# A change to a kernel

A Trainium2 kernel in raw Bass. Each change is traced through the code before it is run; then its result is given, and at the end why.

## The inputs

From the reference program:

~~~python
kernel_name = 'mk_dlrm_tower_d1_rec_r8_75e179'
~~~

The reference program's inputs, by name, type and shape:

~~~text
dense_ctx: float32 [2048, 16]
ids: int32 [2048, 40]
tbl_0: float32 [12500, 32]
tbl_1: float32 [125000, 32]
tbl_2: float32 [1000, 32]
tbl_3: float32 [1000, 32]
tbl_4: float32 [1250, 32]
tbl_5: float32 [1250, 32]
tbl_6: float32 [125000, 32]
tbl_7: float32 [1250, 32]
tbl_8: float32 [1250, 32]
tbl_9: float32 [1250, 32]
tbl_10: float32 [1250, 32]
tbl_11: float32 [12500, 32]
tbl_12: float32 [1000, 32]
tbl_13: float32 [1250, 32]
tbl_14: float32 [125000, 32]
tbl_15: float32 [1250, 32]
tbl_16: float32 [1250, 32]
tbl_17: float32 [1000, 32]
tbl_18: float32 [1250, 32]
tbl_19: float32 [1000, 32]
tbl_20: float32 [12500, 32]
tbl_21: float32 [12500, 32]
tbl_22: float32 [125000, 32]
tbl_23: float32 [12500, 32]
tbl_24: float32 [1000, 32]
tbl_25: float32 [1250, 32]
tbl_26: float32 [1250, 32]
tbl_27: float32 [125000, 32]
tbl_28: float32 [125000, 32]
tbl_29: float32 [12500, 32]
tbl_30: float32 [125000, 32]
tbl_31: float32 [1250, 32]
tbl_32: float32 [1000, 32]
tbl_33: float32 [1000, 32]
tbl_34: float32 [1000, 32]
tbl_35: float32 [1000, 32]
tbl_36: float32 [1000, 32]
tbl_37: float32 [1000, 32]
tbl_38: float32 [1000, 32]
tbl_39: float32 [1000, 32]
W_top1: float32 [32, 512]
b_top1: float32 [512]
W_top2: float32 [512, 256]
b_top2: float32 [256]
W_top3: float32 [256, 1]
L0_rec_W: float32 [780, 32, 32]
L0_rec_dense_w: float32 [780, 16]
L0_rec_dense_b: float32 [16]
L0_rec_gamma: float32 [16]
L0_rec_beta: float32 [16]
~~~

## The kernel

This version passes the check below.

~~~python
import concourse.bass as bass
import concourse.mybir as mybir
from concourse.alu_op_type import AluOpType as ALU
from contextlib import ExitStack
F32 = mybir.dt.float32
I32 = mybir.dt.int32
BF16 = mybir.dt.bfloat16
FP16 = mybir.dt.float16
ACT = mybir.ActivationFunctionType
AX = mybir.AxisListType
FIELDS, EMB, DENSE, BATCH = 40, 32, 16, 2048
LN_EPS = 1e-3
SLOTS = 4
GROUPS = FIELDS // SLOTS
CB = 512
BT = CB // 128
CHUNKS = BATCH // CB
HID1, HID2 = 512, 256
M1, M2 = HID1 // 128, HID2 // 128
ROW = SLOTS * EMB
PICK_P = 125
PICKED = ((2, 3, 12, 17), (19, 24, 32, 33), (34, 35, 36, 37), (38, 39, 4, 5))
PG = len(PICKED)
GATHERED = (7, 8, 9, 10, 13, 15, 16, 18, 25, 26, 31, 0, 11, 20, 21, 23, 29, 1, 6, 14, 22, 27, 28, 30)
FIELD_AT = [f for g in PICKED for f in g] + list(GATHERED)
PICK_V = [[10 if f in (4, 5) else 8 for f in g] for g in PICKED]
V_AT = [[sum(v[:r]) for r in range(SLOTS)] for v in PICK_V]
V_SUM = [sum(v) for v in PICK_V]
STAGE_AT = [sum(V_SUM[:g]) * EMB for g in range(PG + 1)]
PARTS = 3
PAIRS = []
for _s in range(GROUPS):
    PAIRS += [("full", _s, _q) for _q in range(_s)]
    if _s % 2:
        PAIRS.append(("diag", _s - 1, _s))
NP = len(PAIRS)
NH = 2 * NP
FIRST = [min(n for n, p in enumerate(PAIRS) if s in p[1:]) for s in range(GROUPS)]
DIAG = (((0, 1), (0, 2), (0, 3)), ((2, 1), (3, 2), (1, 3)))
W_START = [SLOTS * EMB * sum(1 if p[0] == "full" else 4 for p in PAIRS[:n]) for n in range(NP + 1)]
W_COLS = W_START[-1]
W_CUTS = [0] + [W_START[FIRST[s]] for s in (2, 4, 6, 8)] + [W_COLS]
T_RING = 3
U_RING = 6
X_RING = 12
X_COLS = 16
HOT_LEAD = 2
HOT_RING = 4
STAGE_SLOT = 3
assert STAGE_AT[-1] <= (X_RING - STAGE_SLOT) * BT * ROW
COLS_AT = {3: 4, 4: 5, 9: 6, 14: 7, 25: 8, 30: 9}
PICK_AT = {5: (0, 0), 6: (0, 1), 7: (0, 2), 8: (0, 3), 10: (1, 0), 11: (1, 1), 12: (1, 2), 13: (1, 3),
           26: (2, 0), 27: (2, 1), 28: (2, 2), 29: (2, 3), 31: (3, 0), 32: (3, 1), 33: (3, 2), 34: (3, 3), 35: (3, 4)}
PIECES = list(PICK_AT.values())
def piece_blocks(g, k):
    return [v for v in (2 * k, 2 * k + 1) if v < max(PICK_V[g])]
MLP_KINDS = [("rows", 0), ("turn", 0)] + [("layer1", m) for m in range(M1)] + [("layer2", m) for m in range(M2)] \
    + [("layer3", 0)]
MLP_STEPS = len(MLP_KINDS)
MLP_PLACES = ((2,), (15,), (16,), (17,), (18,), (19,), (20, 21, 22, 23), (36, 37, 38, 39), (41, 42))
MLP_NEEDS = {"turn": 0, "layer1": 1, "layer2": 1 + M1, "layer3": MLP_STEPS - 2}
LN_OPS, ROOT_OP = 10, 5
LN_AT = {3 + n + (1 if n > ROOT_OP else 0): n for n in range(LN_OPS)}
ROOT_AT = 3 + ROOT_OP + 1
def block_no(c, g, v):
    at = [(gg, vv) for gg, k in PIECES for vv in piece_blocks(gg, k)]
    return c * len(at) + at.index((g, v))
BLOCKS = sum(len(piece_blocks(*piece)) for piece in PIECES)
def by_vector(c, v):
    return c == 0 or v % 2 == 0
def hots_made(c, g, v, vector):
    n = block_no(c, g, v) + 1
    first = min(n, BLOCKS)
    rest = [by_vector(1, vv) for gg, k in PIECES for vv in piece_blocks(gg, k)]
    later = sum(rest[i % BLOCKS] == vector for i in range(max(n - BLOCKS, 0)))
    return (first if vector else 0) + later
def side_uses():
    out = [("pick", 0, g) for g in range(PG)]
    for c in range(CHUNKS):
        for p in range(NP):
            if c > 0:
                out += [("mlp", c - 1, n) for n, places in enumerate(MLP_PLACES) if places[0] == p]
            if p in COLS_AT:
                out.append(("cols", c, COLS_AT[p]))
            if c + 1 < CHUNKS and p in PICK_AT and PICK_AT[p][1] == 0:
                out.append(("pick", c + 1, PICK_AT[p][0]))
    return out
SIDE = side_uses()
def tower(nc, ids, pick_ids, wide_scratch, iota, dense_ctx, tables, w_pairs, dense_w, dense_b, gamma, beta, eye, group_sum,
          w1, b1, w2, b2, w3, out):
    ctx = ExitStack()
    with ctx:
        def sb(name, shape, dt=F32):
            return ctx.enter_context(nc.sbuf_tensor(name, shape, dt))
        def sem(name):
            return ctx.enter_context(nc.semaphore(name))
        index = sb("index", [128, CHUNKS * len(GATHERED) * BT], I32)
        x_rows = sb("x_rows", [128, X_RING, BT, ROW])
        x_cols = sb("x_cols", [128, X_COLS, CB])
        w_sb = sb("w_sb", [128, W_COLS])
        parts = [sb(f"parts{g}", [PICK_P, PARTS, V_SUM[g] * EMB], BF16) for g in range(PG)]
        wide = sb("wide", [PICK_P, 2, SLOTS, CB], FP16)
        hot = sb("hot", [PICK_P, HOT_RING, SLOTS, CB], BF16)
        iota_sb = sb("iota_sb", [PICK_P, 2, 18])
        dw = sb("dw", [128, NH * 2, DENSE])
        u = sb("u", [128, U_RING, 2, CB])
        ident = sb("ident", [128, 128])
        gsum = sb("gsum", [128, DENSE])
        ones = sb("ones", [1, 128])
        db_row = sb("db_row", [1, DENSE])
        gamma_b = sb("gamma_b", [128, DENSE])
        beta_b = sb("beta_b", [128, DENSE])
        w1_sb = sb("w1_sb", [2 * DENSE, HID1])
        w2_sb = sb("w2_sb", [128, M1, HID2])
        w3_sb = sb("w3_sb", [128, M2])
        b1_sb = sb("b1_sb", [128, M1])
        b2_sb = sb("b2_sb", [128, M2])
        h_sums = sb("h_sums", [128, CB])
        h_rows = sb("h_rows", [128, BT, DENSE])
        ln_sum = sb("ln_sum", [128, BT])
        ln_mean = sb("ln_mean", [128, BT])
        ln_cent = sb("ln_cent", [128, BT, DENSE])
        ln_sq = sb("ln_sq", [128, BT, DENSE])
        ln_var = sb("ln_var", [128, BT])
        ln_ve = sb("ln_ve", [128, BT])
        ln_root = sb("ln_root", [128, BT])
        ln_rstd = sb("ln_rstd", [128, BT])
        ln_z = sb("ln_z", [128, BT, DENSE])
        ln_g = sb("ln_g", [128, BT, DENSE])
        z_rows = sb("z_rows", [128, BT, 2 * DENSE])
        z_cols = sb("z_cols", [2 * DENSE, CB])
        hid1 = sb("hid1", [128, M1, CB])
        hid2 = sb("hid2", [128, M2, CB])
        y_row = sb("y_row", [1, CB])
        stage = x_rows[0:PICK_P, STAGE_SLOT:, :, :].rearrange("p a b n -> p (a b n)")
        tables_sb = [stage[:, STAGE_AT[g]:STAGE_AT[g + 1]] for g in range(PG)]
        t_ps = ctx.enter_context(nc.psum_tensor("t_ps", [128, T_RING, 2, CB], F32))
        side_ps = ctx.enter_context(nc.psum_tensor("side_ps", [128, CB], F32))
        h_ps = ctx.enter_context(nc.psum_tensor("h_ps", [128, CB], F32))
        def last_ps(n):
            return t_ps[:, n // 2 % T_RING, n % 2, :]
        index_in = [sem(f"index_in{i}") for i in range(2)]
        gathered = [[sem(f"gathered{i}_{s}") for s in range(PG, GROUPS)] for i in range(2)]
        ids_cast, iota_in = sem("ids_cast"), sem("iota_in")
        table_in = [sem(f"table_in{g}") for g in range(PG)]
        wide_in = [sem(f"wide_in{i}") for i in range(2)]
        part_high, part_rest, part_mid, part_low = sem("part_high"), sem("part_rest"), sem("part_mid"), sem("part_low")
        hot_dve, hot_square, hot_act, hot_used = sem("hot_dve"), sem("hot_square"), sem("hot_act"), sem("hot_used")
        pick_ok = sem("pick_ok")
        ident_in, dw_in, small_in = sem("ident_in"), sem("dw_in"), sem("small_in")
        w_in = [sem(f"w_in{i}") for i in range(len(W_CUTS) - 1)]
        dense_in, y_out = sem("dense_in"), sem("y_out")
        cols_tp, cols_ok = sem("cols_tp"), sem("cols_ok")
        t_ok, u_ok, summed = sem("t_ok"), sem("u_ok"), sem("summed")
        h_out, memset_ok = sem("h_out"), sem("memset_ok")
        mlp_mm, mlp_act, ln_op, root = sem("mlp_mm"), sem("mlp_act"), sem("ln_op"), sem("root")
        block = ctx.enter_context(nc.Block())
        small = [(gsum[:, :], group_sum), (db_row[:, :], dense_b), (gamma_b[:, :], gamma.to_broadcast([128, DENSE])),
                 (beta_b[:, :], beta.to_broadcast([128, DENSE])), (w1_sb[:, :], w1),
                 (w2_sb[:, :, :], w2.rearrange("(k p) n -> p k n", p=128)),
                 (w3_sb[:, :], w3), (b1_sb[:, :], b1), (b2_sb[:, :], b2)]
        def half_no(c, p, half):
            return c * NH + 2 * p + half + 1
        def pair_no(c, p):
            return c * NP + p + 1
        def group_no(c, s):
            return c * PG + s + 1 if s < PG else c * (GROUPS - PG) + s - PG + 1
        def group_ok(s):
            return pick_ok if s < PG else cols_ok
        def mlp_no(c, n):
            return c * MLP_STEPS + n + 1
        def x_of(c, s):
            return (c * GROUPS + s) % X_COLS
        def ring_of(c, s):
            return (group_no(c, s) - 1) % X_RING
        @block.gpsimd
        def _(pool):
            pool.dma_start(wide_scratch, pick_ids).then_inc(ids_cast, 16)
            for c in range(CHUNKS):
                for s in range(PG, GROUPS):
                    if (c, s) == (0, PG):
                        pool.wait_ge(index_in[0], 16)
                    if (c, s) == (0, PG + 2):
                        pool.wait_ge(index_in[1], 16)
                    if (c, s) == (0, PG + STAGE_SLOT):
                        pool.wait_ge(part_low, PG)
                    if group_no(c, s) > X_RING:
                        pool.wait_ge(cols_tp, group_no(c, s) - X_RING)
                    for r in range(SLOTS):
                        for bt in range(BT):
                            n = ((group_no(c, s) - 1) * SLOTS + r) * BT + bt
                            pool.indirect_dma_start(
                                x_rows[:, ring_of(c, s), bt, r * EMB:(r + 1) * EMB], None, tables[FIELD_AT[SLOTS * s + r]],
                                bass.IndirectOffsetOnAxis(ap=index[:, n:n + 1], axis=0),
                            ).then_inc(gathered[c % 2][s - PG], 16)
        @block.sync
        def _(sp):
            def load_wide(c, g):
                n = c * PG + g
                if n >= 2:
                    cc, gg = divmod(n - 2, PG)
                    last = max(PICK_V[gg]) - 1
                    sp.wait_ge(hot_dve, hots_made(cc, gg, last, True))
                    if cc > 0:
                        sp.wait_ge(hot_act, hots_made(cc, gg, last, False))
                src = wide_scratch[SLOTS * g:SLOTS * (g + 1), c * CB:(c + 1) * CB]
                sp.dma_start(wide[:, n % 2, :, :], src.unsqueeze(0).to_broadcast([PICK_P, SLOTS, CB])).then_inc(wide_in[n % 2], 16)
            first = 2 * SLOTS * BT
            sp.dma_start(index[:, 0:first], ids[:, 0:first]).then_inc(index_in[0], 16)
            for g in range(PG):
                for r in range(SLOTS):
                    at = V_AT[g][r] * EMB
                    sp.dma_start(tables_sb[g][:, at:at + PICK_V[g][r] * EMB],
                                 tables[PICKED[g][r]].rearrange("(p v) e -> p (v e)", p=PICK_P)).then_inc(table_in[g], 16)
                if g == 0:
                    sp.dma_start(iota_sb[:, :, :], iota).then_inc(iota_in, 16)
                    sp.wait_ge(ids_cast, 16)
                    load_wide(0, 0)
                    load_wide(0, 1)
            sp.dma_start(ident[:, :], eye).then_inc(ident_in, 16)
            sp.dma_start(w_sb[:, W_CUTS[0]:W_CUTS[1]], w_pairs[:, W_CUTS[0]:W_CUTS[1]]).then_inc(w_in[0], 16)
            for k in range(SLOTS):
                sp.dma_start(dw[k * EMB:(k + 1) * EMB, :, :],
                             dense_w[k:k + 1].to_broadcast([EMB, NH * 2, DENSE])).then_inc(dw_in, 16)
            sp.dma_start(index[:, first:], ids[:, first:]).then_inc(index_in[1], 16)
            load_wide(0, 2)
            load_wide(0, 3)
            for i in range(1, len(W_CUTS) - 1):
                sp.dma_start(w_sb[:, W_CUTS[i]:W_CUTS[i + 1]], w_pairs[:, W_CUTS[i]:W_CUTS[i + 1]]).then_inc(w_in[i], 16)
            for dst, src in small:
                sp.dma_start(dst, src).then_inc(small_in, 16)
            for c in range(1, CHUNKS):
                for g in range(PG):
                    load_wide(c, g)
        @block.scalar
        def _(act):
            def cols_out(c, s):
                if s < PG:
                    act.wait_ge(hot_used, block_no(c, s, max(PICK_V[s]) - 1) + 1)
                else:
                    act.wait_ge(cols_tp, group_no(c, s))
                if c * GROUPS + s >= X_COLS:
                    act.wait_ge(u_ok, half_no((c * GROUPS + s - X_COLS) // GROUPS, NP - 1, 1))
                nc.scalar.activation(x_cols[:, x_of(c, s), :], side_ps[:, :], ACT.Copy).then_inc(group_ok(s), 1)
            def split_high(g):
                act.wait_ge(table_in[g], 16 * SLOTS)
                nc.scalar.activation(parts[g][:, 0, :], tables_sb[g], ACT.Copy).then_inc(part_high, 1)
            def split_mid(g):
                act.wait_ge(part_rest, g + 1)
                nc.scalar.activation(parts[g][:, 1, :], tables_sb[g], ACT.Copy).then_inc(part_mid, 1)
            def hots(c, g, v):
                n = block_no(c, g, v)
                if v <= 1:
                    act.wait_ge(wide_in[(c * PG + g) % 2], 16 * ((c * PG + g) // 2 + 1))
                if n >= HOT_RING:
                    act.wait_ge(hot_used, n - HOT_RING + 1)
                for half in (0, 1):
                    if v >= PICK_V[g][2 * half]:
                        continue
                    column = v + (8 if PICK_V[g][2 * half] == 10 else 0)
                    op = nc.scalar.activation(hot[:, n % HOT_RING, 2 * half:2 * half + 2, :],
                                              wide[:, (c * PG + g) % 2, 2 * half:2 * half + 2, :], ACT.Square,
                                              bias=iota_sb[:, 1, column:column + 1])
                op.then_inc(hot_square, 1)
                act.wait_ge(hot_square, hots_made(c, g, v, False))
                used = slice(0 if v < PICK_V[g][0] else 2, SLOTS)
                nc.scalar.activation(hot[:, n % HOT_RING, used, :], hot[:, n % HOT_RING, used, :], ACT.Relu,
                                     bias=1.0, scale=-1.0).then_inc(hot_act, 1)
            def sums_out(c):
                act.wait_ge(summed, pair_no(c, NP - 1))
                if c >= 1:
                    act.wait_ge(mlp_mm, mlp_no(c - 1, 0))
                nc.scalar.activation(h_sums[:, :], h_ps[:, :], ACT.Copy).then_inc(h_out, 1)
            def load_dense(c):
                if c >= 1:
                    act.wait_ge(mlp_mm, mlp_no(c - 1, 1))
                act.dma_start(z_rows[:, :, DENSE:2 * DENSE], dense_ctx[c].rearrange("(b p) n -> p b n", p=128))\
                   .then_inc(dense_in, 16)
            def norm_root(c):
                act.wait_ge(ln_op, c * LN_OPS + ROOT_OP + 1)
                nc.scalar.activation(ln_root[:, :], ln_ve[:, :], ACT.Sqrt).then_inc(root, 1)
            def mlp_step(c, n, ps):
                kind, m = MLP_KINDS[n]
                act.wait_ge(mlp_mm, mlp_no(c, n))
                if kind == "rows":
                    op = nc.scalar.activation(h_rows[:, :, :], ps[:, 0:BT * DENSE]
                                              .rearrange("p (b d) -> p b d", d=DENSE), ACT.Copy)
                elif kind == "turn":
                    op = nc.scalar.activation(z_cols[:, :], ps[0:2 * DENSE, :], ACT.Copy)
                elif kind == "layer1":
                    op = nc.scalar.activation(hid1[:, m, :], ps, ACT.Relu, bias=b1_sb[:, m:m + 1])
                elif kind == "layer2":
                    op = nc.scalar.activation(hid2[:, m, :], ps, ACT.Relu, bias=b2_sb[:, m:m + 1])
                else:
                    if c >= 1:
                        act.wait_ge(y_out, 16 * c)
                    op = nc.scalar.activation(y_row[:, :], ps[0:1, :], ACT.Copy)
                op.then_inc(mlp_act, 1)
                if kind == "layer3":
                    act.wait_ge(mlp_act, mlp_no(c, n))
                    act.dma_start(out[c:c + 1, :], y_row[:, :]).then_inc(y_out, 16)
            act.wait_ge(iota_in, 16)
            for g in range(PG):
                split_high(g)
                split_mid(g)
                if g >= 1:
                    cols_out(0, g - 1)
            cols_out(0, PG - 1)
            for c in range(CHUNKS):
                for p in range(NP):
                    if c > 0:
                        if p == 1:
                            act.wait_ge(small_in, 16 * len(small))
                            sums_out(c - 1)
                            load_dense(c - 1)
                        if p == ROOT_AT:
                            norm_root(c - 1)
                        for n, places in enumerate(MLP_PLACES):
                            if p == places[-1]:
                                mlp_step(c - 1, n, side_ps[:, :])
                    if p in COLS_AT:
                        cols_out(c, COLS_AT[p])
                    if c + 1 < CHUNKS:
                        if p in PICK_AT and PICK_AT[p] == (PICK_AT[p][0], (max(PICK_V[PICK_AT[p][0]]) - 1) // 2):
                            cols_out(c + 1, PICK_AT[p][0])
                        if p + HOT_LEAD in PICK_AT:
                            g, k = PICK_AT[p + HOT_LEAD]
                            for v in piece_blocks(g, k):
                                if not by_vector(c + 1, v):
                                    hots(c + 1, g, v)
            sums_out(CHUNKS - 1)
            load_dense(CHUNKS - 1)
            for n in range(MLP_STEPS):
                mlp_step(CHUNKS - 1, n, last_ps(n))
                if n == 0:
                    norm_root(CHUNKS - 1)
            act.wait_ge(y_out, 16 * CHUNKS)
        @block.vector
        def _(dve):
            def multiply(c, p, half):
                kind, a, b = PAIRS[p]
                n = half_no(c, p, half) - 1
                dve.wait_ge(t_ok, n + 1)
                if p == 0 or max(a, b) > max(PAIRS[p - 1][1:]):
                    dve.wait_ge(group_ok(max(a, b)), group_no(c, max(a, b)))
                if n >= U_RING:
                    dve.wait_ge(summed, (n - U_RING) // 2 + 1)
                g = x_of(c, b if kind == "full" or half else a)
                nc.vector.tensor_tensor(u[:, n % U_RING], t_ps[:, n % T_RING],
                                        x_cols[:, g:g + 1, :].to_broadcast([128, 2, CB]), ALU.mult).then_inc(u_ok, 1)
            def over_rows(ap):
                return ap.unsqueeze(1).to_broadcast([128, BT, DENSE])
            def over_dense(ap):
                return ap.unsqueeze(2).to_broadcast([128, BT, DENSE])
            def norm_op(c, n):
                if n == 0:
                    dve.wait_ge(mlp_act, mlp_no(c, 0))
                else:
                    dve.wait_ge(ln_op, c * LN_OPS + n)
                if n == 0:
                    op = nc.vector.tensor_reduce(ln_sum[:, :], h_rows[:, :, :], AX.X, ALU.add)
                elif n == 1:
                    op = nc.vector.tensor_scalar(ln_mean[:, :], ln_sum[:, :], 1.0 / DENSE, None, ALU.mult)
                elif n == 2:
                    op = nc.vector.tensor_tensor(ln_cent[:, :, :], h_rows[:, :, :], over_dense(ln_mean[:, :]), ALU.subtract)
                elif n == 3:
                    op = nc.vector.tensor_tensor(ln_sq[:, :, :], ln_cent[:, :, :], ln_cent[:, :, :], ALU.mult)
                elif n == 4:
                    op = nc.vector.tensor_reduce(ln_var[:, :], ln_sq[:, :, :], AX.X, ALU.add)
                elif n == 5:
                    op = nc.vector.tensor_scalar(ln_ve[:, :], ln_var[:, :], 1.0 / DENSE, LN_EPS, ALU.mult, ALU.add)
                elif n == 6:
                    dve.wait_ge(root, c + 1)
                    op = nc.vector.reciprocal(ln_rstd[:, :], ln_root[:, :])
                elif n == 7:
                    op = nc.vector.tensor_tensor(ln_z[:, :, :], ln_cent[:, :, :], over_dense(ln_rstd[:, :]), ALU.mult)
                elif n == 8:
                    op = nc.vector.tensor_tensor(ln_g[:, :, :], ln_z[:, :, :], over_rows(gamma_b[:, :]), ALU.mult)
                else:
                    op = nc.vector.tensor_tensor(z_rows[:, :, 0:DENSE], ln_g[:, :, :], over_rows(beta_b[:, :]), ALU.add)
                op.then_inc(ln_op, 1)
            def split_rest(g):
                dve.wait_ge(part_high, g + 1)
                nc.vector.tensor_tensor(tables_sb[g], tables_sb[g], parts[g][:, 0, :], ALU.subtract).then_inc(part_rest, 1)
            def split_low(g):
                dve.wait_ge(part_mid, g + 1)
                nc.vector.tensor_tensor(parts[g][:, 2, :], tables_sb[g], parts[g][:, 1, :], ALU.subtract).then_inc(part_low, 1)
            def hots(c, g, v):
                n = block_no(c, g, v)
                if v <= 1:
                    dve.wait_ge(wide_in[(c * PG + g) % 2], 16 * ((c * PG + g) // 2 + 1))
                if n >= HOT_RING:
                    dve.wait_ge(hot_used, n - HOT_RING + 1)
                if len(set(PICK_V[g])) == 1:
                    op = nc.vector.tensor_scalar(hot[:, n % HOT_RING, :, :], wide[:, (c * PG + g) % 2, :, :],
                                                 iota_sb[:, 0, v:v + 1], None, ALU.is_equal)
                else:
                    for half in (0, 1):
                        if v >= PICK_V[g][2 * half]:
                            continue
                        column = v + (8 if PICK_V[g][2 * half] == 10 else 0)
                        op = nc.vector.tensor_scalar(hot[:, n % HOT_RING, 2 * half:2 * half + 2, :],
                                                     wide[:, (c * PG + g) % 2, 2 * half:2 * half + 2, :],
                                                     iota_sb[:, 0, column:column + 1], None, ALU.is_equal)
                op.then_inc(hot_dve, 1)
            nc.vector.memset(h_ps[:, :], 0.0).then_inc(memset_ok, 1)
            nc.vector.memset(ones[:, :], 1.0).then_inc(memset_ok, 1)
            nc.vector.memset(ln_ve[:, :], 1.0).then_inc(memset_ok, 1)
            split_rest(0)
            split_low(0)
            dve.wait_ge(iota_in, 16)
            for g in range(PG):
                for v in range(max(PICK_V[g])):
                    hots(0, g, v)
                    if v == 3 and g + 1 < PG:
                        split_rest(g + 1)
                        split_low(g + 1)
            for c in range(CHUNKS):
                for p in range(NP):
                    multiply(c, p, 0)
                    multiply(c, p, 1)
                    if c + 1 < CHUNKS and p + HOT_LEAD + 1 in PICK_AT:
                        g, k = PICK_AT[p + HOT_LEAD + 1]
                        for v in piece_blocks(g, k):
                            if by_vector(c + 1, v):
                                hots(c + 1, g, v)
                    if c > 0 and p in LN_AT:
                        if LN_AT[p] == 0:
                            dve.wait_ge(small_in, 16 * len(small))
                        norm_op(c - 1, LN_AT[p])
            for n in range(LN_OPS):
                norm_op(CHUNKS - 1, n)
        @block.tensor
        def _(pe):
            def side_free(use):
                at = SIDE.index(use)
                if at > 0:
                    kind, c, n = SIDE[at - 1]
                    if kind in ("cols", "pick"):
                        pe.wait_ge(group_ok(n), group_no(c, n))
                    else:
                        pe.wait_ge(mlp_act, mlp_no(c, n))
            def transpose_rows(c, s):
                side_free(("cols", c, s))
                pe.wait_ge(gathered[c % 2][s - PG], 16 * SLOTS * BT * (c // 2 + 1))
                for bt in range(BT):
                    last = nc.tensor.transpose(side_ps[:, bt * 128:(bt + 1) * 128], x_rows[:, ring_of(c, s), bt, :],
                                               ident[:, :])
                last.then_inc(cols_tp, 1)
            def pick(c, g, v):
                n = block_no(c, g, v)
                if by_vector(c, v):
                    pe.wait_ge(hot_dve, hots_made(c, g, v, True))
                else:
                    pe.wait_ge(hot_act, hots_made(c, g, v, False))
                for part in range(PARTS):
                    for r in range(SLOTS):
                        if v < PICK_V[g][r]:
                            at = (V_AT[g][r] + v) * EMB
                            last = nc.tensor.matmul(side_ps[r * EMB:(r + 1) * EMB, :], parts[g][:, part, at:at + EMB],
                                                    hot[:, n % HOT_RING, r, :], start=v == 0 and part == 0,
                                                    stop=v == PICK_V[g][r] - 1 and part == PARTS - 1)
                last.then_inc(hot_used, 1)
            def pick_piece(c, g, k):
                if k == 0:
                    side_free(("pick", c, g))
                for v in piece_blocks(g, k):
                    pick(c, g, v)
            def products(c, p, half):
                kind, a, b = PAIRS[p]
                n = half_no(c, p, half) - 1
                if n >= T_RING:
                    pe.wait_ge(u_ok, n - T_RING + 1)
                at = W_START[p]
                for i in range(2):
                    if kind == "full":
                        r = 2 * half + i
                        rows = slice(r * EMB, (r + 1) * EMB)
                        last = nc.tensor.matmul(t_ps[:, n % T_RING, i, :], w_sb[rows, at:at + ROW],
                                                x_cols[rows, x_of(c, a), :], start=True, stop=True)
                    else:
                        w = at + (2 * half + i) * ROW
                        last = nc.tensor.matmul(t_ps[:, n % T_RING, i, :], w_sb[:, w:w + ROW],
                                                x_cols[:, x_of(c, b if half else a), :], start=True, stop=True)
                last.then_inc(t_ok, 1)
            def sums(c, p):
                for half in (0, 1):
                    n = half_no(c, p, half) - 1
                    pe.wait_ge(u_ok, n + 1)
                    for i in range(2):
                        r = 2 * half + i
                        last = nc.tensor.matmul(h_ps[32 * r:32 * r + DENSE, :], dw[:, 4 * p + r, :],
                                                u[:, n % U_RING, i, :], start=p == 0, stop=p == NP - 1)
                last.then_inc(summed, 1)
            def mlp_step(c, n, ps, share=0, shares=1):
                kind, m = MLP_KINDS[n]
                if n >= 1 and share == 0:
                    pe.wait_ge(mlp_act, mlp_no(c, MLP_NEEDS[kind]))
                if kind == "rows":
                    pe.wait_ge(h_out, c + 1)
                    for bt in range(BT):
                        dst = ps[:, bt * DENSE:(bt + 1) * DENSE]
                        nc.tensor.matmul(dst, h_sums[:, bt * 128:(bt + 1) * 128], gsum[:, :], start=True, stop=False)
                        last = nc.tensor.matmul(dst, ones[:, :], db_row[:, :], start=False, stop=True)
                elif kind == "turn":
                    pe.wait_ge(ln_op, (c + 1) * LN_OPS)
                    pe.wait_ge(dense_in, 16 * (c + 1))
                    for bt in range(BT):
                        last = nc.tensor.transpose(ps[0:2 * DENSE, bt * 128:(bt + 1) * 128], z_rows[:, bt, :], ident[:, :])
                elif kind == "layer1":
                    last = nc.tensor.matmul(ps, w1_sb[:, m * 128:(m + 1) * 128], z_cols[:, :], start=True, stop=True)
                elif kind == "layer2":
                    for k in range(share * M1 // shares, (share + 1) * M1 // shares):
                        last = nc.tensor.matmul(ps, w2_sb[:, k, m * 128:(m + 1) * 128], hid1[:, k, :],
                                                start=k == 0, stop=k == M1 - 1)
                else:
                    for k in range(share * M2 // shares, (share + 1) * M2 // shares):
                        last = nc.tensor.matmul(ps[0:1, :], w3_sb[:, k:k + 1], hid2[:, k, :],
                                                start=k == 0, stop=k == M2 - 1)
                if share == shares - 1:
                    last.then_inc(mlp_mm, 1)
            pe.wait_ge(ident_in, 16)
            for g in range(PG):
                pe.wait_ge(part_low, g + 1)
                for k in range(-(-max(PICK_V[g]) // 2)):
                    pick_piece(0, g, k)
            pe.wait_ge(memset_ok, 3)
            pe.wait_ge(pick_ok, group_no(0, 1))
            for c in range(CHUNKS):
                for p in range(NP):
                    if p == 0 or max(PAIRS[p][1:]) > max(PAIRS[p - 1][1:]):
                        pe.wait_ge(group_ok(max(PAIRS[p][1:])), group_no(c, max(PAIRS[p][1:])))
                    for i, at in enumerate(W_CUTS[:-1]):
                        if c == 0 and at == W_START[p]:
                            pe.wait_ge(w_in[i], 16)
                    products(c, p, 0)
                    products(c, p, 1)
                    if c > 0:
                        for n, places in enumerate(MLP_PLACES):
                            if p in places:
                                if p == places[0]:
                                    side_free(("mlp", c - 1, n))
                                mlp_step(c - 1, n, side_ps[:, :], places.index(p), len(places))
                    if p in COLS_AT:
                        transpose_rows(c, COLS_AT[p])
                    if c + 1 < CHUNKS and p in PICK_AT:
                        pick_piece(c + 1, *PICK_AT[p])
                    if p > 0:
                        if c == 0 and p == 1:
                            pe.wait_ge(dw_in, 16 * SLOTS)
                        if c > 0 and p == 1:
                            pe.wait_ge(h_out, c)
                        sums(c, p - 1)
                    elif c > 0:
                        sums(c - 1, NP - 1)
                        if c == 1:
                            pe.wait_ge(small_in, 16 * len(small))
            sums(CHUNKS - 1, NP - 1)
            for n in range(MLP_STEPS):
                mlp_step(CHUNKS - 1, n, last_ps(n))
def kernel(**inputs):
    import numpy as np
    import concourse.bacc as bacc
    from concourse.bass_utils import run_bass_kernel_spmd
    arr = {k: np.asarray(v) for k, v in inputs.items()}
    w_in, dense_in = arr["L0_rec_W"], arr["L0_rec_dense_w"]
    w_pairs = np.zeros((SLOTS, EMB, W_COLS), np.float32)
    dense_w = np.zeros((SLOTS, NH * 2, DENSE), np.float32)
    def place(at, tile, fi, fj, r, s):
        lo, hi = min(fi, fj), max(fi, fj)
        pair = lo * (FIELDS - 1) - lo * (lo - 1) // 2 + hi - lo - 1
        w_pairs[r, :, at + s * EMB:at + (s + 1) * EMB] = w_in[pair] if fi < fj else w_in[pair].T
        dense_w[s, tile] = dense_in[pair]
    for p, (kind, a, b) in enumerate(PAIRS):
        if kind == "full":
            for r in range(SLOTS):
                for s in range(SLOTS):
                    place(W_START[p], 4 * p + r, FIELD_AT[SLOTS * a + r], FIELD_AT[SLOTS * b + s], r, s)
        else:
            for half, g in enumerate((a, b)):
                for i in range(2):
                    for r, s in DIAG[i]:
                        place(W_START[p] + (2 * half + i) * ROW, 4 * p + 2 * half + i, FIELD_AT[SLOTS * g + r],
                              FIELD_AT[SLOTS * g + s], r, s)
    ids = arr["ids"].reshape(CHUNKS, BT, 128, FIELDS)[:, :, :, list(GATHERED)]
    ids = ids.transpose(2, 0, 3, 1).reshape(128, CHUNKS * len(GATHERED) * BT)
    rows = np.concatenate([v * np.arange(PICK_P)[:, None] + np.arange(v)[None, :] for v in (8, 10)], axis=1)
    data = {
        "ids": ids,
        "pick_ids": arr["ids"][:, [f for g in PICKED for f in g]].T,
        "iota": np.stack([rows, -rows], axis=1).astype(np.float32),
        "dense_ctx": arr["dense_ctx"].reshape(CHUNKS, CB, DENSE),
        **{f"tbl_{f}": arr[f"tbl_{f}"] for f in range(FIELDS)},
        "w_pairs": w_pairs.reshape(SLOTS * EMB, W_COLS),
        "dense_w": dense_w,
        "dense_b": arr["L0_rec_dense_b"].reshape(1, DENSE),
        "gamma": arr["L0_rec_gamma"].reshape(1, DENSE),
        "beta": arr["L0_rec_beta"].reshape(1, DENSE),
        "eye": np.eye(128, dtype=np.float32),
        "group_sum": np.tile(np.eye(32, DENSE, dtype=np.float32), (SLOTS, 1)),
        "w1": arr["W_top1"],
        "b1": np.ascontiguousarray(arr["b_top1"].reshape(M1, 128).T),
        "w2": arr["W_top2"],
        "b2": np.ascontiguousarray(arr["b_top2"].reshape(M2, 128).T),
        "w3": np.ascontiguousarray(arr["W_top3"].reshape(M2, 128).T),
    }
    nc = bacc.Bacc("TRN2", target_bir_lowering=False, num_devices=1)
    arrays, aps = {}, {}
    for name, a in data.items():
        arrays[f"in_{name}"] = np.ascontiguousarray(a)
        aps[name] = nc.dram_tensor(f"in_{name}", a.shape, mybir.dt.from_np(a.dtype), kind="ExternalInput").ap()
    out = nc.dram_tensor("out", (CHUNKS, CB), F32, kind="ExternalOutput").ap()
    wide_scratch = nc.dram_tensor("wide_scratch", (PG * SLOTS, BATCH), FP16).ap()
    tower(nc, aps["ids"], aps["pick_ids"], wide_scratch, aps["iota"], aps["dense_ctx"], [aps[f"tbl_{f}"] for f in range(FIELDS)], aps["w_pairs"], aps["dense_w"],
          aps["dense_b"], aps["gamma"], aps["beta"], aps["eye"], aps["group_sum"], aps["w1"], aps["b1"], aps["w2"],
          aps["b2"], aps["w3"], out)
    r = run_bass_kernel_spmd(nc, [arrays], core_ids=[0])
    return r.results[0]["out"].reshape(BATCH, 1)
~~~

## The check

Each version is built for the chip and then run in the instruction-level simulator with its race detector on. The run must end, and the outputs must be finite and agree with the reference within bounds. A version can fail by a data race, a semaphore race, a deadlock, NaN or inf, wrong values, a read of memory that it has not written, or a refusal by the build. The simulator fills memory that was never written with NaN and refuses most reads of bytes that still belong to an earlier tile.

## Change 1, to the kernel above

~~~diff
--- before.py
+++ after.py
@@ -18,7 +18,7 @@
 HID1, HID2 = 512, 256
 M1, M2 = HID1 // 128, HID2 // 128
 ROW = SLOTS * EMB
-PICK_P = 125
+PICK_P = 128
 PICKED = ((2, 3, 12, 17), (19, 24, 32, 33), (34, 35, 36, 37), (38, 39, 4, 5))
 PG = len(PICKED)
 GATHERED = (7, 8, 9, 10, 13, 15, 16, 18, 25, 26, 31, 0, 11, 20, 21, 23, 29, 1, 6, 14, 22, 27, 28, 30)
@@ -48,10 +48,14 @@
 HOT_RING = 4
 STAGE_SLOT = 3
 assert STAGE_AT[-1] <= (X_RING - STAGE_SLOT) * BT * ROW
-COLS_AT = {3: 4, 4: 5, 9: 6, 14: 7, 25: 8, 30: 9}
-PICK_AT = {5: (0, 0), 6: (0, 1), 7: (0, 2), 8: (0, 3), 10: (1, 0), 11: (1, 1), 12: (1, 2), 13: (1, 3),
+COLS_AT = {3: 4, 4: 5, 10: 6, 19: 7, 25: 8, 30: 9}
+PICK_AT = {6: (0, 0), 7: (0, 1), 8: (0, 2), 9: (0, 3), 11: (1, 0), 12: (1, 1), 13: (1, 2), 14: (1, 3),
            26: (2, 0), 27: (2, 1), 28: (2, 2), 29: (2, 3), 31: (3, 0), 32: (3, 1), 33: (3, 2), 34: (3, 3), 35: (3, 4)}
 PIECES = list(PICK_AT.values())
+OWN_PICKS = {0: [(2, 0), (2, 1)], 1: [(2, 2), (2, 3)], 2: [(3, 0), (3, 1), (3, 2)], 3: [(3, 3), (3, 4)]}
+OWN_HOTS = {(0, 0): [(2, 0)], (0, 1): [(2, 1)], (1, 0): [(2, 2)], (1, 1): [(2, 3)], (2, 0): [(3, 0)], (2, 1): [(3, 1), (3, 2)],
+            (3, 0): [(3, 3)], (3, 1): [(3, 4)]}
+DW_EARLY = 4 * 8
 def piece_blocks(g, k):
     return [v for v in (2 * k, 2 * k + 1) if v < max(PICK_V[g])]
 MLP_KINDS = [("rows", 0), ("turn", 0)] + [("layer1", m) for m in range(M1)] + [("layer2", m) for m in range(M2)] \
@@ -75,9 +79,11 @@
     later = sum(rest[i % BLOCKS] == vector for i in range(max(n - BLOCKS, 0)))
     return (first if vector else 0) + later
 def side_uses():
-    out = [("pick", 0, g) for g in range(PG)]
+    out = [("pick", 0, 0), ("pick", 0, 1)]
     for c in range(CHUNKS):
         for p in range(NP):
+            if c == 0 and p in OWN_PICKS:
+                out += [("pick", 0, g) for g, k in OWN_PICKS[p] if k == 0]
             if c > 0:
                 out += [("mlp", c - 1, n) for n, places in enumerate(MLP_PLACES) if places[0] == p]
             if p in COLS_AT:
@@ -86,7 +92,7 @@
                 out.append(("pick", c + 1, PICK_AT[p][0]))
     return out
 SIDE = side_uses()
-def tower(nc, ids, pick_ids, wide_scratch, iota, dense_ctx, tables, w_pairs, dense_w, dense_b, gamma, beta, eye, group_sum,
+def tower(nc, ids, pick_ids, wide_scratch, pick_tables, iota, dense_ctx, tables, w_pairs, dense_w, dense_b, gamma, beta, eye, group_sum,
           w1, b1, w2, b2, w3, out):
     ctx = ExitStack()
     with ctx:
@@ -147,7 +153,7 @@
         part_high, part_rest, part_mid, part_low = sem("part_high"), sem("part_rest"), sem("part_mid"), sem("part_low")
         hot_dve, hot_square, hot_act, hot_used = sem("hot_dve"), sem("hot_square"), sem("hot_act"), sem("hot_used")
         pick_ok = sem("pick_ok")
-        ident_in, dw_in, small_in = sem("ident_in"), sem("dw_in"), sem("small_in")
+        ident_in, dw_in, dw_late_in, small_in = sem("ident_in"), sem("dw_in"), sem("dw_late_in"), sem("small_in")
         w_in = [sem(f"w_in{i}") for i in range(len(W_CUTS) - 1)]
         dense_in, y_out = sem("dense_in"), sem("y_out")
         cols_tp, cols_ok = sem("cols_tp"), sem("cols_ok")
@@ -203,30 +209,35 @@
                     sp.wait_ge(hot_dve, hots_made(cc, gg, last, True))
                     if cc > 0:
                         sp.wait_ge(hot_act, hots_made(cc, gg, last, False))
-                src = wide_scratch[SLOTS * g:SLOTS * (g + 1), c * CB:(c + 1) * CB]
-                sp.dma_start(wide[:, n % 2, :, :], src.unsqueeze(0).to_broadcast([PICK_P, SLOTS, CB])).then_inc(wide_in[n % 2], 16)
+                sp.dma_start(wide[:, n % 2, :, :].rearrange("p r n -> p (r n)"),
+                             wide_scratch[n:n + 1, :].to_broadcast([PICK_P, SLOTS * CB])).then_inc(wide_in[n % 2], 16)
             first = 2 * SLOTS * BT
             sp.dma_start(index[:, 0:first], ids[:, 0:first]).then_inc(index_in[0], 16)
-            for g in range(PG):
-                for r in range(SLOTS):
-                    at = V_AT[g][r] * EMB
-                    sp.dma_start(tables_sb[g][:, at:at + PICK_V[g][r] * EMB],
-                                 tables[PICKED[g][r]].rearrange("(p v) e -> p (v e)", p=PICK_P)).then_inc(table_in[g], 16)
-                if g == 0:
-                    sp.dma_start(iota_sb[:, :, :], iota).then_inc(iota_in, 16)
-                    sp.wait_ge(ids_cast, 16)
-                    load_wide(0, 0)
-                    load_wide(0, 1)
+            def load_table(g):
+                sp.dma_start(tables_sb[g], pick_tables[:, STAGE_AT[g]:STAGE_AT[g + 1]]).then_inc(table_in[g], 16)
+            def load_w(i):
+                sp.dma_start(w_sb[:, W_CUTS[i]:W_CUTS[i + 1]], w_pairs[:, W_CUTS[i]:W_CUTS[i + 1]]).then_inc(w_in[i], 16)
+            def load_dw(tiles, landed):
+                for k in range(SLOTS):
+                    src = dense_w[k:k + 1, tiles]
+                    sp.dma_start(dw[k * EMB:(k + 1) * EMB, tiles, :],
+                                 src.to_broadcast([EMB, src.shape[1], DENSE])).then_inc(landed, 16)
+            load_table(0)
+            sp.dma_start(iota_sb[:, :, :], iota).then_inc(iota_in, 16)
+            load_table(1)
+            load_w(0)
+            load_dw(slice(0, DW_EARLY), dw_in)
+            load_table(2)
+            load_table(3)
+            load_w(1)
+            sp.dma_start(index[:, first:], ids[:, first:]).then_inc(index_in[1], 16)
             sp.dma_start(ident[:, :], eye).then_inc(ident_in, 16)
-            sp.dma_start(w_sb[:, W_CUTS[0]:W_CUTS[1]], w_pairs[:, W_CUTS[0]:W_CUTS[1]]).then_inc(w_in[0], 16)
-            for k in range(SLOTS):
-                sp.dma_start(dw[k * EMB:(k + 1) * EMB, :, :],
-                             dense_w[k:k + 1].to_broadcast([EMB, NH * 2, DENSE])).then_inc(dw_in, 16)
-            sp.dma_start(index[:, first:], ids[:, first:]).then_inc(index_in[1], 16)
+            load_w(2)
+            load_dw(slice(DW_EARLY, None), dw_late_in)
+            for i in range(3, len(W_CUTS) - 1):
+                load_w(i)
             load_wide(0, 2)
             load_wide(0, 3)
-            for i in range(1, len(W_CUTS) - 1):
-                sp.dma_start(w_sb[:, W_CUTS[i]:W_CUTS[i + 1]], w_pairs[:, W_CUTS[i]:W_CUTS[i + 1]]).then_inc(w_in[i], 16)
             for dst, src in small:
                 sp.dma_start(dst, src).then_inc(small_in, 16)
             for c in range(1, CHUNKS):
@@ -243,7 +254,7 @@
                     act.wait_ge(u_ok, half_no((c * GROUPS + s - X_COLS) // GROUPS, NP - 1, 1))
                 nc.scalar.activation(x_cols[:, x_of(c, s), :], side_ps[:, :], ACT.Copy).then_inc(group_ok(s), 1)
             def split_high(g):
-                act.wait_ge(table_in[g], 16 * SLOTS)
+                act.wait_ge(table_in[g], 16)
                 nc.scalar.activation(parts[g][:, 0, :], tables_sb[g], ACT.Copy).then_inc(part_high, 1)
             def split_mid(g):
                 act.wait_ge(part_rest, g + 1)
@@ -299,15 +310,23 @@
                 if kind == "layer3":
                     act.wait_ge(mlp_act, mlp_no(c, n))
                     act.dma_start(out[c:c + 1, :], y_row[:, :]).then_inc(y_out, 16)
+            act.wait_ge(ids_cast, 16)
+            for g in (0, 1):
+                act.dma_start(wide[:, g, :, :].rearrange("p r n -> p (r n)"),
+                              wide_scratch[g:g + 1, :].to_broadcast([PICK_P, SLOTS * CB])).then_inc(wide_in[g], 16)
             act.wait_ge(iota_in, 16)
             for g in range(PG):
                 split_high(g)
                 split_mid(g)
-                if g >= 1:
-                    cols_out(0, g - 1)
-            cols_out(0, PG - 1)
+                if g == 1:
+                    cols_out(0, 0)
+            cols_out(0, 1)
             for c in range(CHUNKS):
                 for p in range(NP):
+                    if c == 0 and p in OWN_PICKS:
+                        for g, k in OWN_PICKS[p]:
+                            if k == (max(PICK_V[g]) - 1) // 2:
+                                cols_out(0, g)
                     if c > 0:
                         if p == 1:
                             act.wait_ge(small_in, 16 * len(small))
@@ -409,16 +428,23 @@
             split_rest(0)
             split_low(0)
             dve.wait_ge(iota_in, 16)
-            for g in range(PG):
+            for g in (0, 1):
                 for v in range(max(PICK_V[g])):
                     hots(0, g, v)
-                    if v == 3 and g + 1 < PG:
-                        split_rest(g + 1)
-                        split_low(g + 1)
+                    if (g, v) == (0, 3):
+                        split_rest(1)
+                        split_low(1)
+            for g in range(2, PG):
+                split_rest(g)
+                split_low(g)
             for c in range(CHUNKS):
                 for p in range(NP):
-                    multiply(c, p, 0)
-                    multiply(c, p, 1)
+                    for half in (0, 1):
+                        multiply(c, p, half)
+                        if c == 0:
+                            for g, k in OWN_HOTS.get((p, half), []):
+                                for v in piece_blocks(g, k):
+                                    hots(0, g, v)
                     if c + 1 < CHUNKS and p + HOT_LEAD + 1 in PICK_AT:
                         g, k = PICK_AT[p + HOT_LEAD + 1]
                         for v in piece_blocks(g, k):
@@ -519,8 +545,7 @@
                                                 start=k == 0, stop=k == M2 - 1)
                 if share == shares - 1:
                     last.then_inc(mlp_mm, 1)
-            pe.wait_ge(ident_in, 16)
-            for g in range(PG):
+            for g in (0, 1):
                 pe.wait_ge(part_low, g + 1)
                 for k in range(-(-max(PICK_V[g]) // 2)):
                     pick_piece(0, g, k)
@@ -541,13 +566,22 @@
                                 if p == places[0]:
                                     side_free(("mlp", c - 1, n))
                                 mlp_step(c - 1, n, side_ps[:, :], places.index(p), len(places))
+                    if c == 0 and p in OWN_PICKS:
+                        for g, k in OWN_PICKS[p]:
+                            if k == 0:
+                                pe.wait_ge(part_low, g + 1)
+                            pick_piece(0, g, k)
                     if p in COLS_AT:
+                        if (c, p) == (0, min(COLS_AT)):
+                            pe.wait_ge(ident_in, 16)
                         transpose_rows(c, COLS_AT[p])
                     if c + 1 < CHUNKS and p in PICK_AT:
                         pick_piece(c + 1, *PICK_AT[p])
                     if p > 0:
                         if c == 0 and p == 1:
                             pe.wait_ge(dw_in, 16 * SLOTS)
+                        if c == 0 and 4 * (p - 1) == DW_EARLY:
+                            pe.wait_ge(dw_late_in, 16 * SLOTS)
                         if c > 0 and p == 1:
                             pe.wait_ge(h_out, c)
                         sums(c, p - 1)
@@ -584,10 +618,19 @@
                               FIELD_AT[SLOTS * g + s], r, s)
     ids = arr["ids"].reshape(CHUNKS, BT, 128, FIELDS)[:, :, :, list(GATHERED)]
     ids = ids.transpose(2, 0, 3, 1).reshape(128, CHUNKS * len(GATHERED) * BT)
+    pick_tables = np.zeros((PICK_P, STAGE_AT[-1]), np.float32)
+    for g, fields in enumerate(PICKED):
+        for r, f in enumerate(fields):
+            at, table = STAGE_AT[g] + V_AT[g][r] * EMB, arr[f"tbl_{f}"]
+            padded = np.zeros((PICK_P * PICK_V[g][r], EMB), np.float32)
+            padded[:len(table)] = table
+            pick_tables[:, at:at + PICK_V[g][r] * EMB] = padded.reshape(PICK_P, -1)
     rows = np.concatenate([v * np.arange(PICK_P)[:, None] + np.arange(v)[None, :] for v in (8, 10)], axis=1)
     data = {
         "ids": ids,
-        "pick_ids": arr["ids"][:, [f for g in PICKED for f in g]].T,
+        "pick_ids": arr["ids"][:, [f for g in PICKED for f in g]].reshape(CHUNKS, CB, PG, SLOTS).transpose(0, 2, 3, 1)
+        .reshape(CHUNKS * PG, SLOTS * CB),
+        "pick_tables": pick_tables,
         "iota": np.stack([rows, -rows], axis=1).astype(np.float32),
         "dense_ctx": arr["dense_ctx"].reshape(CHUNKS, CB, DENSE),
         **{f"tbl_{f}": arr[f"tbl_{f}"] for f in range(FIELDS)},
@@ -610,8 +653,8 @@
         arrays[f"in_{name}"] = np.ascontiguousarray(a)
         aps[name] = nc.dram_tensor(f"in_{name}", a.shape, mybir.dt.from_np(a.dtype), kind="ExternalInput").ap()
     out = nc.dram_tensor("out", (CHUNKS, CB), F32, kind="ExternalOutput").ap()
-    wide_scratch = nc.dram_tensor("wide_scratch", (PG * SLOTS, BATCH), FP16).ap()
-    tower(nc, aps["ids"], aps["pick_ids"], wide_scratch, aps["iota"], aps["dense_ctx"], [aps[f"tbl_{f}"] for f in range(FIELDS)], aps["w_pairs"], aps["dense_w"],
+    wide_scratch = nc.dram_tensor("wide_scratch", (CHUNKS * PG, SLOTS * CB), FP16).ap()
+    tower(nc, aps["ids"], aps["pick_ids"], wide_scratch, aps["pick_tables"], aps["iota"], aps["dense_ctx"], [aps[f"tbl_{f}"] for f in range(FIELDS)], aps["w_pairs"], aps["dense_w"],
           aps["dense_b"], aps["gamma"], aps["beta"], aps["eye"], aps["group_sum"], aps["w1"], aps["b1"], aps["w2"],
           aps["b2"], aps["w3"], out)
     r = run_bass_kernel_spmd(nc, [arrays], core_ids=[0])
~~~

### Trace

1. The diff in order.
- `PICK_P` 125→128: partition counts of `parts`, `wide`, `hot`, `iota_sb`, `stage`.
- `COLS_AT` and `PICK_AT` reshuffled; `OWN_PICKS`, `OWN_HOTS`, `DW_EARLY` = 32 added. `side_uses` places picks 2 and 3 of chunk 0 inside the pair loop.
- `wide_scratch` becomes [16, 2048], one row per (chunk, group).
- SP: one DMA per table group from `pick_tables`, `dw` split over `dw_in`/`dw_late_in`, the `ids_cast` wait removed, loads reordered.
- Scalar: waits `ids_cast`, issues the first two `wide` loads; `cols_out(0,2)`, `cols_out(0,3)` move into the loop.
- Vector: hots of groups 2, 3 go between multiplies. PE: picks likewise; `ident_in` and `dw_late_in` waits placed.
- Host: padded tables, reordered pick ids.

2. Shapes. V_SUM is 32, 32, 32, 36, so STAGE_AT[-1] = 132·32 = 4224, against 9·4·128 = 4608. The stage lies in x_rows slots 3 to 11. Partition counts of 128 are legal, and free bytes per partition do not grow. Slots of 8 cover 1024 rows and slots of 10 cover 1280. The old load viewed the tables as exactly 125·v rows, so the padding rows are zeros and `reshape(PICK_P, -1)` puts row v·p+j at partition p, matching `v * np.arange(PICK_P)`. All 128 partitions of `iota_sb` and `parts` are written.

3. Id layout. `.reshape(CHUNKS, CB, PG, SLOTS).transpose(0, 2, 3, 1)` gives row c·4+g holding r·512+b. `wide[:, n % 2]` flattened as (r n) reads the same order. Ids below 2048 are exact in FP16.

4. Does SP read `wide_scratch` before the cast, now that its wait is gone? SP's first such read is `load_wide(0, 2)`, with n = 2: it waits `hot_dve` ≥ hots_made(0,0,7) = 8. Those hots waited `wide_in[0]` ≥ 16, raised by Scalar's DMA, which was issued after `act.wait_ge(ids_cast, 16)`. The chain orders it after the cast.

5. Two queues increment `wide_in[0]`. Can Vector's wait for 16 or 32 mix them? The DMA notes of the Trainium skill warn of two in-flight DMAs sharing a semaphore. Here the second is issued only once eight hots have finished, after the first reached 16. `wide_in[1]` is alike: n = 3 waits `hot_dve` ≥ 16. The load for n = 4 waits 24 and n = 5 waits 34, so each slot has one DMA in flight. Scalar reads no `wide` in chunk 0 (`by_vector`).

6. Prologue progress. Scalar: split 0, split 1, `cols_out(0,0)` (hot_used ≥ 8), splits 2, 3, `cols_out(0,1)` (≥ 16). Vector: split 0, hots 0..3, split 1, hots 4..15, splits 2, 3. PE: blocks 0..7, then `side_free` needs pick_ok 1, then 8..15. Hot 12 needs hot_used 9, hence pick_ok 1; Scalar gets there because Vector's split 1 lies before hot 4. Vector's split 2 comes after hot 15, which needs hot_used 12, served by PE with part_low 2. No cycle.

7. Chunk 0, p = 0: PE issues t 0 and 1, then blocks 16..19. `side_free(("pick",0,2))` waits pick_ok 2; `part_low` ≥ 3 is waited. Vector makes 16, 17 after multiply 0 and 18, 19 after multiply 1. p = 1: products n = 3 need u_ok 1; blocks 20..23 follow; Scalar's `cols_out(0,2)` matches (2,3) at hot_used 24. p = 2: both PE and Vector wait pick_ok 3. Hot 28 needs hot_used 25, and PE has issued both products before block 24. p = 3: multiply n = 6 needs summed 1, from `sums(0,0)` at PE p = 1 with `dw_in`. Blocks 30..33 close group 3, `cols_out(0,3)` precedes `cols_out(0,4)`, and `side_free` for cols 4 waits pick_ok 4. Group 3 is first needed at p = 4. Good.

8. Join with chunk 1. Vector p = 3 makes 34 after 33 (`p + 3` = 6), needing hot_used 31, met in PE's p = 3. Scalar makes 35 at p = 4, needing 32. Vector at p = 5 makes block 38, needing hot_used 35, from PE p = 6; PE's products there, n = 12 and 13, need u_ok 10 and 11, while Vector had already issued multiplies up to n = 11. It moves on. `block_no` order is unchanged: group 0, 1, 2, 3.

9. New side slots for a middle chunk: picks 6..9, cols 10, picks 11..14, mlp 15..19, cols 7 also at 19, mlp 20..23. At 19 PE, Scalar and `side_uses` all take mlp before cols. No accumulation is split by another use: 20..23, 26..29, 31..35, 36..39 and 41..42 are undisturbed. Groups 6 and 7 are first needed at p = 18 and 24, produced at 10 and 19. At p = 9 Scalar's `norm_root` needs Vector's p = 8, whose hot needs block 4 of that chunk, picked at PE p = 8. Vector p = 10 needs block 8, picked at PE p = 11 after cols 6, which Scalar drains at 10. The last chunk has no picks and keeps the same order.

10. `x_cols` reuse: index 16 (c = 1, s = 6) waits u_ok of all chunk 0; index 26 waits all chunk 1 at chunk 2's p = 10. Neither waits on its own chunk.

11. x_rows stage against gathers: groups 4..6 use slots 0..2; group 7 waits `part_low` ≥ PG, after every split read the stage. SP has no blocking wait before its tables and second index load.

12. `dw`: `sums(0,p-1)` uses tiles 4(p−1)..+3. With 32 early tiles, the first late use is p = 9, exactly where `4 * (p - 1) == DW_EARLY` waits 64; four late DMAs give 64. `ident` is first read in `transpose_rows(0,4)` at p = 3, with the wait just before. `w_in` waits stay. `table_in` ≥ 16 matches a single DMA.

13. Leftover: sixteen `tbl_` inputs are declared but no longer read on chip; the printed lines show no check against that.

14. Weighed: nothing fails. The riskiest new access is SP's read of `wide_scratch` together with the shared `wide_in`, closed by `sp.wait_ge(hot_dve, hots_made(cc, gg, last, True))` following Scalar's `ids_cast` wait. The forecast is a pass.

Verdict before the run: it passes the check (chance of passing: 87 in 100).

### Result

The version passed the check. It also gave the right result on a Trainium2 chip.

## Why change 1 passed

A near version deadlocked:

~~~text
DeadlockException: Deadlock detected!
simulate(): machine quiescent with 19 timeline(s) still parked — deadlock:
  core 0 I-1244: parked on SemWait { wait: SyncWait { sync_type: semaphore, id: 126, ant_name: Some("hot_dve"), wait_mode: sem_ge_imm, wait_value: Some(8), wait_reg: None }, receive_overhead_ns: 0 }
  core 0 I-1297: parked on SemWait { wait: SyncWait { sync_type: semaphore, id: 116, ant_name: Some("table_in0"), wait_mode: sem_ge_imm, wait_value: Some(64), wait_reg: None }, receive_overhead_ns: 8 }
[cut]
~~~

From that version to this one:

~~~diff
--- before.py
+++ after.py
@@ -49,6 +49,6 @@
 STAGE_SLOT = 3
 assert STAGE_AT[-1] <= (X_RING - STAGE_SLOT) * BT * ROW
-COLS_AT = {3: 4, 4: 5, 9: 6, 14: 7, 25: 8, 30: 9}
-PICK_AT = {5: (0, 0), 6: (0, 1), 7: (0, 2), 8: (0, 3), 10: (1, 0), 11: (1, 1), 12: (1, 2), 13: (1, 3),
+COLS_AT = {3: 4, 4: 5, 10: 6, 19: 7, 25: 8, 30: 9}
+PICK_AT = {6: (0, 0), 7: (0, 1), 8: (0, 2), 9: (0, 3), 11: (1, 0), 12: (1, 1), 13: (1, 2), 14: (1, 3),
            26: (2, 0), 27: (2, 1), 28: (2, 2), 29: (2, 3), 31: (3, 0), 32: (3, 1), 33: (3, 2), 34: (3, 3), 35: (3, 4)}
 PIECES = list(PICK_AT.values())
@@ -255,5 +255,5 @@
                 nc.scalar.activation(x_cols[:, x_of(c, s), :], side_ps[:, :], ACT.Copy).then_inc(group_ok(s), 1)
             def split_high(g):
-                act.wait_ge(table_in[g], 16 * SLOTS)
+                act.wait_ge(table_in[g], 16)
                 nc.scalar.activation(parts[g][:, 0, :], tables_sb[g], ACT.Copy).then_inc(part_high, 1)
             def split_mid(g):
~~~

The easiest place to break was the table count. `load_table(g)` now issues one DMA per group with `.then_inc(table_in[g], 16)`. Before the change, four DMAs per group gave 64, which matched `16 * SLOTS`. The line that keeps this version right is `act.wait_ge(table_in[g], 16)` in `split_high`.

The near version kept `16 * SLOTS`. Its message shows I-1297 parked on `table_in0` for 64, a value that a single increment of 16 never reaches; this is likely Scalar's `split_high(0)`. `part_high` then stays 0, so Vector stops in `split_rest(0)` before its first `hots`. I-1244, parked on `hot_dve` for 8, is likely SP's `load_wide(0, 2)`, since PE would stop earlier at `part_low`. The new `COLS_AT` and `PICK_AT` places concern work beyond that point, so they did not cause this deadlock; the old places with the corrected wait were not run.

The deciding rule is arithmetic from the code: a wait must not exceed the sum of the increments. The Trainium skill's DMA page adds that only the full 16 means all data has landed, so 16 is also enough to order the read after the load.

The moved scratch read is ordered as well: SP's `hot_dve` wait follows hots that needed Scalar's load, issued after `act.wait_ge(ids_cast, 16)`.

The trace in hindsight. The forecast was right. Step 12 decided it: "`table_in` ≥ 16 matches a single DMA" is exactly the line where the near version hung. It was given one short sentence, while the trace named the `wide_scratch` read as the riskiest access. Steps 6 to 8 followed the slot and side-bank waits to the join with chunk 1. The pass agrees with step 13 that unused `tbl_` inputs bring no refusal, a point which the trace left to unseen builder behaviour. The separately reported chip run gave the right result.

To carry over. When several DMAs that increment one semaphore are merged into one, recount every wait on that semaphore against the new total, since a threshold left at the old sum parks its engine and all that follow from it.
